# A change to a kernel

A Trainium2 kernel in raw Bass. Each change is traced through the code before it is run; then its result is given, and at the end why.

## The inputs

From the reference program:

~~~python
kernel_name = 'mk_conv_attn_hybrid_d4_conv_nchw128_r4_ca248a'
~~~

The reference program's inputs, by name, type and shape:

~~~text
x: float32 [16, 32, 16, 16]
L0_conv_A: float32 [16, 16]
L0_conv_Bm: float32 [16, 64]
L0_conv_Cm: float32 [64, 16]
L0_conv_D: float32 [64]
L0_conv_W_in: float32 [64, 32]
L0_conv_b_in: float32 [64]
L0_conv_W_out: float32 [32, 64]
L0_conv_b_out: float32 [32]
L0_conv_gamma: float32 [32]
L0_conv_beta: float32 [32]
L1_conv_w1: float32 [16, 32]
L1_conv_b1: float32 [16]
L1_conv_a1: float32 []
L1_conv_w2: float32 [16, 32]
L1_conv_b2: float32 [16]
L1_conv_a2: float32 []
L1_conv_wa: float32 [32, 32]
L1_conv_ba: float32 [32]
L1_conv_aa: float32 []
L2_attn_wq: float32 [32, 32]
L2_attn_wk: float32 [32, 32]
L2_attn_wv: float32 [32, 32]
L2_attn_wo: float32 [32, 32]
L2_attn_lora_A_q: float32 [8, 32]
L2_attn_lora_B_q: float32 [32, 8]
L2_attn_lora_A_k: float32 [8, 32]
L2_attn_lora_B_k: float32 [32, 8]
L2_attn_lora_A_v: float32 [8, 32]
L2_attn_lora_B_v: float32 [32, 8]
L2_ffn_W: float32 [32, 32]
L2_ffn_V: float32 [32, 32]
L2_ffn_gamma: float32 [32]
L2_ffn_beta: float32 [32]
L3_attn_fwd_in_proj: float32 [32, 164]
L3_attn_fwd_conv_w: float32 [96, 4]
L3_attn_fwd_conv_b: float32 [96]
L3_attn_fwd_A_log: float32 [4]
L3_attn_fwd_dt_bias: float32 [4]
L3_attn_fwd_D: float32 [4]
L3_attn_fwd_norm_w: float32 [64]
L3_attn_fwd_out_proj: float32 [64, 32]
L3_attn_bwd_in_proj: float32 [32, 164]
L3_attn_bwd_conv_w: float32 [96, 4]
L3_attn_bwd_conv_b: float32 [96]
L3_attn_bwd_A_log: float32 [4]
L3_attn_bwd_dt_bias: float32 [4]
L3_attn_bwd_D: float32 [4]
L3_attn_bwd_norm_w: float32 [64]
L3_attn_bwd_out_proj: float32 [64, 32]
L3_ffn_ffn_w1: float32 [33, 19, 32, 128]
L3_ffn_ffn_b1: float32 [33, 19, 128]
L3_ffn_ffn_w2: float32 [33, 19, 128, 32]
L3_ffn_ffn_b2: float32 [33, 19, 32]
L3_ffn_wq: float32 [33, 19, 32, 32]
L3_ffn_wk: float32 [33, 19, 32, 32]
L3_ffn_wv: float32 [33, 19, 32, 32]
L3_ffn_wo: float32 [33, 19, 32, 32]
L3_ffn_attn_mask: bool [33, 19]
L3_ffn_ffn_mask: bool [33, 19]
~~~

## The kernel

This version passes the check below. Parts that the changes do not touch are left out, as marked.

~~~python
from contextlib import ExitStack
import numpy as np
import concourse.bass as bass
from concourse import mybir
ALU = mybir.AluOpType
ACT = mybir.ActivationFunctionType
F32 = mybir.dt.float32
BF16 = mybir.dt.bfloat16
U32 = mybir.dt.uint32
I32 = mybir.dt.int32
AX = mybir.AxisListType.X
P = 128
B, C, T = 16, 32, 256
G = P // C
J = B // G
N = J * T
HALF = N // 2
TT = T // P
HEADS = 4
HD = C // HEADS
E2 = 2 * C
NS = 16
PH = E2 // HEADS
K = 4
UNROLL = 16
NB, NOPS, HID = 33, 19, 128
EPS = 1e-5
MASKED = -1e30
WEIGHTS = [
    ("ident", P), ("avg_c", P), ("block", P), ("eps", 1), ("zero", 1), ("one", 1),
# ... lines 31 to 45 left out
COL = {}
NW = 0
# ... lines 48 to 50 left out
CONSTS = [("identb", P), ("zeros", P), ("mask_above", P), ("mask_below", P), ("zeros2", P),
          ("sel_rows", 2 * G * P), ("sel_cols", 2 * G * HEADS)]
CCOL = {}
NC = 0
# ... lines 55 to 57 left out
def hybrid_block(nc, x, weights, consts, w1, b1, w2, b2, wq, wk, wv, wo, attn_mask, ffn_mask, out, upto=99, dump=None):
    with ExitStack() as ctx:
        def sb(name, shape, dt=F32):
            return ctx.enter_context(nc.sbuf_tensor(name, shape, dt))
        class Signals(dict):
            def __missing__(self, what):
                self[what] = ctx.enter_context(nc.semaphore("s_" + what.replace(" ", "_")))
                return self[what]
        s = Signals()
        class Chain:
            def __init__(self, eng, sem):
                self.eng, self.sem, self.n = eng, sem, 0
            def __call__(self, ins):
                self.n += 1
                ins.then_inc(self.sem, 1)
                self.eng.wait_ge(self.sem, self.n)
        ps = ctx.enter_context(nc.psum_tensor("ps", [P, 8, HALF], F32))
        wsb = sb("wsb", [P, NW])
        csb = sb("csb", [P, NC], BF16)
        def W(name, rows=P):
            at, w = COL[name]
            return wsb[0:rows, at:at + w]
        def CB(name, rows=P):
            at, w = CCOL[name]
            return csb[0:rows, at:at + w]
        def CB_pair(first, second):
            assert CCOL[first][0] + CCOL[first][1] == CCOL[second][0]
            return csb[:, CCOL[first][0]:CCOL[second][0] + CCOL[second][1]]
        def banks(a, b):
            return ps[:, a:b, :].rearrange("p a b -> p (a b)")
        X = sb("X", [P, N])
        xc = sb("xc", [P, N])
        sq = sb("sq", [P, N])
        xn = sb("xn", [P, N])
# ... lines 92 to 102 left out
        prob = sb("prob", [P, 2, 3 * HALF])
        oat = sb("oat", [P, N])
        lora = sb("lora", [P, 3, P])
        den = sb("den", [P, N])
# ... lines 107 to 109 left out
            def __init__(self):
                self.at = 0
            def __call__(self, *dims):
                n = int(np.prod(dims))
                v = arena[:, self.at:self.at + n]
                self.at += n
                assert self.at <= 29696
                names = " ".join("abcd"[:len(dims)])
                if len(dims) == 1:
                    return v
                return v.rearrange(f"p ({names}) -> p {names}", **dict(zip("abcd", dims)))
        at = Arena()
# ... lines 122 to 126 left out
        at = Arena()
# ... lines 128 to 135 left out
        nm = sb("nm", [P, 2, P], BF16)
        fst = sb("fst", [P, 8])
        at = Arena()
# ... lines 139 to 161 left out
        def halves(t):
            return [t[:, h * HALF:(h + 1) * HALF] for h in range(2)]
        def norm_tensor(pe, n):
            for h in range(2):
                pe.wait_ge(s["X ready"], n + 1)
                nc.tensor.matmul(ps[:, h, :], W("avg_c"), halves(X)[h], start=True, stop=True).then_inc(s["mean"], 1)
            for h in range(2):
                pe.wait_ge(s["squares"], 2 * n + h + 1)
                nc.tensor.matmul(ps[:, 2 + h, :], W("avg_c"), halves(sq)[h], start=True, stop=True).then_inc(s["variance"], 1)
        def norm_vector(dve, n):
            for h in range(2):
                dve.wait_ge(s["mean"], 2 * n + h + 1)
                nc.vector.tensor_tensor(halves(xc)[h], halves(X)[h], ps[:, h, :], ALU.subtract).then_inc(s["centred"], 1)
            for h in range(2):
                dve.wait_ge(s["sigma"], 2 * n + h + 1)
                nc.vector.reciprocal(halves(sq)[h], halves(sq)[h]).then_inc(s["1/sigma"], 1)
            for h in range(2):
                dve.wait_ge(s["1/sigma"], 2 * n + h + 1)
                nc.vector.tensor_tensor(halves(xn)[h], halves(xc)[h], halves(sq)[h], ALU.mult).then_inc(s["normalised"], 1)
        def norm_scalar(act, n):
            for h in range(2):
                act.wait_ge(s["centred"], 2 * n + h + 1)
                nc.scalar.activation(halves(sq)[h], halves(xc)[h], ACT.Square).then_inc(s["squares"], 1)
            for h in range(2):
                act.wait_ge(s["variance"], 2 * n + h + 1)
                nc.scalar.activation(halves(sq)[h], ps[:, 2 + h, :], ACT.Sqrt, bias=W("eps")).then_inc(s["sigma"], 1)
        def recur_tensor(pe, n, wt, states):
            for tc in range(TT):
                with pe.Fori(0, P // UNROLL) as turn:
                    t0 = turn * UNROLL
                    for k in range(UNROLL):
                        pe.wait_ge(s["state"], t0 + (n * T + tc * P + k + 1))
                        nc.tensor.matmul(ps[:, tc, :].rearrange("p (j t) -> p j t", j=J)[:, :, bass.ds(t0 + k, 1)],
                                         wt, states[:, :, bass.ds(t0 + (tc * P + k), 1)],
                                         start=False, stop=True, skip_group_check=True).then_inc(s["pre-state"], 1)
        def recur_scalar(act, n, func, states):
            for tc in range(TT):
                with act.Fori(0, P // UNROLL) as turn:
                    t0 = turn * UNROLL
                    for k in range(UNROLL):
                        act.wait_ge(s["pre-state"], t0 + (n * T + tc * P + k + 1))
                        nc.scalar.activation(states[:, :, bass.ds(t0 + (tc * P + k + 1), 1)],
                                             ps[:, tc, :].rearrange("p (j t) -> p j t", j=J)[:, :, bass.ds(t0 + k, 1)],
                                             func).then_inc(s["state"], 1)
        def dve_y(dve, d, quarter):
            dve.wait_ge(s["M products"], 3 * B * d + 12 * (quarter + 1))
            if quarter == 0 and d == 1:
                dve.wait_ge(s["M rows turned"], 1)
            src = ps[:, 6 + quarter % 2, :].rearrange("p (g a e) -> p a g e", g=G, a=TT)
            nc.vector.tensor_copy(yt[:, quarter * TT:(quarter + 1) * TT, :, :], src).then_inc(s["M y"], 1)
        at = Arena()
        w1z = at(G, HID)
        wbd = at(4, P)
# ... lines 215 to 223 left out
        op_at = sb("op_at", [1, 8], U32)
        masks = sb("masks", [1, 2, NB * NOPS], I32)
        either = at(NB * NOPS)[0:1].bitcast(I32)
        rnm = sb("rnm", [J * TT * G, 2, P], BF16)
        def routed(name, eng, attention, feed_forward, picked):
            count = [eng.alloc_register(f"n_{what}") for what in ("pick", "attention", "ffn")]
            for r in count:
                eng.reg_mov(r, 0)
            op, any_, use_a, use_f = (eng.alloc_register(r) for r in ("op", "any_mask", "attention_mask", "ffn_mask"))
            eng.wait_ge(s["op picked"], 1)
            eng.reg_load(op, op_at[0:1, 0:1])
            with eng.Fori(0, NB) as block_i:
                at_op = nc.s_assert_within(block_i * NOPS + eng.snap(op), 0, NB * NOPS - 1)
                eng.reg_load(any_, either[0:1, bass.ds(at_op, 1)])
                with eng.If_ne(any_, 0):
                    eng.reg_load(use_a, masks[0:1, 0, bass.ds(at_op, 1)])
                    eng.reg_load(use_f, masks[0:1, 1, bass.ds(at_op, 1)])
                    o = nc.s_assert_within(eng.snap(op), 0, NOPS - 1)
                    with eng.If_ne(use_a, 0):
                        attention(block_i, o, eng.snap(count[1]))
                        eng.reg_add(count[1], count[1], 1)
                    eng.reg_add(count[0], count[0], 1)
                    with eng.If_ne(use_f, 0):
                        feed_forward(block_i, o, eng.snap(count[2]))
                        eng.reg_add(count[2], count[2], 1)
                    picked(eng.snap(count[0]))
                    eng.wait_ge(s["op picked"], eng.snap(count[0]) + 1)
                    eng.sem_inc(s[name + " saw the pick"], 1)
                    eng.reg_load(op, op_at[0:1, 0:1])
        M_BLOCKS = (((0, 0), (0, 1), (1, 1)), ((0, 0), (1, 0), (1, 1)))
        block = ctx.enter_context(nc.Block())
        @block.sync
        def _(sp):
            sp.dma_start(Xj, xr).then_inc(s["x loaded"], 16)
            sp.dma_start(wsb[:], weights).then_inc(s["weights loaded"], 16)
            sp.dma_start(csb[:], consts).then_inc(s["consts loaded"], 16)
            if upto >= 4:
                sp.wait_ge(s["M weights"], 1)
                sp.wait_ge(s["normalised"], 8)
                for i in range(K):
                    for g in range(G):
                        sp.dma_start(xs[C * i:C * i + C, :, g, K - 1 - i:K - 1 - i + T],
                                     xn[C * g:C * g + C, :].rearrange("p (j t) -> p j t", j=J)).then_inc(s["M stack"], 16)
            if upto < 99:
                sp.wait_ge(s["stage done"], 1)
                if dump == "X":
                    sp.dma_start(out.rearrange("(j g) c h w -> (g c) j (h w)", g=G), Xj).then_inc(s["stored"], 16)
                sp.wait_ge(s["stored"], 16)
                return
            sp.dma_start(masks[:, 0, :], attn_mask.rearrange("(a n) o -> a (n o)", a=1)).then_inc(s["masks loaded"], 16)
            sp.dma_start(masks[:, 1, :], ffn_mask.rearrange("(a n) o -> a (n o)", a=1)).then_inc(s["masks loaded"], 16)
            sp.wait_ge(s["R cleared"], 1)
            def attention(i, op, n):
                for m, w in enumerate((wq, wk, wv, wo)):
                    for g in range(G):
                        sp.dma_start(wbd[C * g:C * g + C, m, C * g:C * g + C],
                                     w[bass.ds(i, 1), bass.ds(op, 1), :, :].rearrange("a b c d -> (a b c) d"))\
                            .then_inc(s["R attention weights"], 16)
            def feed_forward(i, op, n):
                at = (bass.ds(i, 1), bass.ds(op, 1))
                for g in range(G):
                    sp.dma_start(w1z[C * g:C * g + C, g, :], w1[at[0], at[1], :, :].rearrange("a b c d -> (a b c) d"))\
                        .then_inc(s["R ffn weights"], 16)
                sp.dma_start(b1s, b1[at[0], at[1], :].rearrange("a b (c d) -> (a b c) d", d=1)).then_inc(s["R ffn weights"], 16)
                sp.dma_start(w2s, w2[at[0], at[1], :, :].rearrange("a b c d -> (a b c) d")).then_inc(s["R ffn weights"], 16)
                sp.dma_start(b2s, b2[at[0], at[1], :].rearrange("a b (c d) -> (a b) c d", d=1).to_broadcast([G, C, 1]))\
                    .then_inc(s["R ffn weights"], 16)
            routed("sync", sp, attention, feed_forward, lambda n: None)
            sp.wait_ge(s["X ready"], 6)
            sp.dma_start(out.rearrange("(j g) c h w -> (g c) j (h w)", g=G), Xj).then_inc(s["stored"], 16)
            sp.wait_ge(s["stored"], 16)
        @block.tensor
        def _(pe):
# ... lines 297 to 467 left out
                nc.tensor.matmul(ps[:, tc, :], W("ident"), xnj[:, :, tc * P:(tc + 1) * P], start=True, stop=True)
# ... lines 469 to 512 left out
                def scores(b):
                    j, g = b // G, b % G
                    for n, (st_, tt_) in enumerate(blocks):
                        mm = nc.tensor.matmul(ps[:, 4 + b % 2, n * P:(n + 1) * P], bz[:, g, j, st_ * P:(st_ + 1) * P],
                                              cpj[:, j, tt_ * P:(tt_ + 1) * P], start=(n == 0), stop=(n == 2))
                    mm.then_inc(s["M CB"], 1)
# ... lines 519 to 574 left out
            def attention(i, op, n):
                pe.wait_ge(s["R attention weights"], n * 256 + 256)
                for m in range(3):
                    for h in range(2):
                        mm = nc.tensor.matmul(ps[:, 2 * m + h, :], wbd[:, m, :], halves(xn)[h], start=True, stop=True)
                    mm.then_inc(s["R proj"], 1)
                pe.wait_ge(s["R copied"], n * 3 + 3)
                for jt in range(J * TT):
                    mm = nc.tensor.matmul(ps[:, 6 + jt // 4, (jt % 4) * P:(jt % 4 + 1) * P], oat[:, jt * P:(jt + 1) * P],
                                          W("ident"), is_transpose=True, start=True, stop=True)
                mm.then_inc(s["R values turned"], 1)
                pe.wait_ge(s["R keys"], n + 1)
                q = rq[:, 0, :].rearrange("p (j t) -> p j t", j=J)
                for b in range(B):
                    j, g = b // G, b % G
                    if b >= 4:
                        pe.wait_ge(s["R max"], n * B + (b - 3))
                    for qt in range(TT):
                        mm = nc.tensor.matmul(ps[:, b % 4, qt * T:(qt + 1) * T], q[:, j, qt * P:(qt + 1) * P], rkz[:, g, j, :],
                                              start=True, stop=True)
                    mm.then_inc(s["R scores"], 1)
                pe.wait_ge(s["R max"], n * B + B)
                nc.tensor.matmul(ps[0:J * TT * G, 4, 0:P], rmb, W("neg_ident"), start=True, stop=True).then_inc(s["R max rows"], 1)
                pe.wait_ge(s["R max parts"], n * 2 + 2)
                pe.wait_ge(s["R values by token"], n + 1)
                rows = J * TT * G
                for b in range(B + 1):
                    if b < B:
                        j, g = b // G, b % G
                        if b >= 4:
                            pe.wait_ge(s["R exp"], n * B + (b - 3))
                        for kt in range(TT):
                            nc.tensor.matmul(ps[:, b % 4, kt * T:(kt + 1) * T], rkz[:, g, j, kt * P:(kt + 1) * P], q[:, j, :],
                                             start=(kt == 0), stop=False)
                            for qt in range(TT):
                                row = (j * TT + qt) * G + g
                                for part in range(2):
                                    c0 = kt * T + qt * P
                                    mm = nc.tensor.matmul(ps[:, b % 4, c0:c0 + P],
                                                          CB("identb", rows)[:, row:row + 1].to_broadcast([rows, P]),
                                                          rnm[:, part, :], start=False, stop=(kt == 1 and qt == 1 and part == 1))
                        mm.then_inc(s["R scores T"], 1)
                    if b >= 1:
                        j, g = (b - 1) // G, (b - 1) % G
                        pe.wait_ge(s["R exp"], n * B + b)
                        for kt in range(TT):
                            pk = prob[:, (b - 1) % 2, kt * T:(kt + 1) * T]
                            cols = slice((j % 2) * T, (j % 2 + 1) * T)
                            nc.tensor.matmul(ps[C * g:C * g + C, 4 + j // 2, cols], vt[:, j * TT + kt, C * g:C * g + C], pk,
                                             start=(kt == 0), stop=(kt == TT - 1))
                            mm = nc.tensor.matmul(ps[C * g:C * g + C, 6 + j // 2, cols], W("ones32"), pk,
                                                  start=(kt == 0), stop=(kt == TT - 1))
                        mm.then_inc(s["R pv"], 1)
                pe.wait_ge(s["R attended"], n + 1)
                for h in range(2):
                    mm = nc.tensor.matmul(ps[:, h, :], wbd[:, 3, :], halves(oat)[h], start=True, stop=True)
                mm.then_inc(s["R attention out"], 1)
                pe.wait_ge(s["R attention written"], n + 1)
            def feed_forward(i, op, n):
                pe.wait_ge(s["R ffn weights"], n * 112 + 112)
                for k in range(2 * G + 1):
                    if k < 2 * G:
                        if k >= 4:
                            done = s["R relu scalar"] if k % 2 == 0 else s["R relu vector"]
                            pe.wait_ge(done, n * 4 + (k - 4) // 2 + 1)
                        nc.tensor.matmul(ps[:, k % 4, :], w1z[:, k % G, :], halves(xn)[k // G], start=True, stop=True)\
                            .then_inc(s["R hidden"], 1)
                    if k >= 1:
                        m = k - 1
                        pe.wait_ge(s["R relu scalar"] if m % 2 == 0 else s["R relu vector"], n * 4 + m // 2 + 1)
                        g = m % G
                        nc.tensor.matmul(ps[C * g:C * g + C, 4 + m // G, :], w2s, hidden[:, m, :], start=True, stop=True)\
                            .then_inc(s["R ffn out"], 1)
            routed("tensor", pe, attention, feed_forward, lambda n: None)
        @block.scalar
        def _(act):
# ... lines 651 to 734 left out
            def attention(i, op, n):
                for m, dst in enumerate((rq[:, 0, :], rq[:, 1, :], oat[:])):
                    act.wait_ge(s["R proj"], n * 3 + (m + 1))
                    nc.scalar.activation(dst, banks(2 * m, 2 * m + 2), ACT.Copy).then_inc(s["R copied"], 1)
                act.wait_ge(s["R values turned"], n + 1)
                nc.scalar.activation(vt[:].rearrange("p a b -> p (a b)"), banks(6, 8), ACT.Copy).then_inc(s["R values by token"], 1)
                for b in range(B):
                    act.wait_ge(s["R scores T"], n * B + (b + 1))
                    if b >= 2:
                        act.wait_ge(s["R pv"], n * B + (b - 1))
                    nc.scalar.activation(prob[:, b % 2, 0:HALF], ps[:, b % 4, :], ACT.Exp, scale=C ** -0.5).then_inc(s["R exp"], 1)
            def feed_forward(i, op, n):
                act.wait_ge(s["R ffn weights"], n * 112 + 112)
                for k in range(0, 2 * G, 2):
                    act.wait_ge(s["R hidden"], n * 8 + (k + 1))
                    nc.scalar.activation(hidden[:, k, :], ps[:, k % 4, :], ACT.Relu, bias=b1s).then_inc(s["R relu scalar"], 1)
            routed("scalar", act, attention, feed_forward, lambda n: None)
        @block.vector
        def _(dve):
# ... lines 754 to 762 left out
            nc.vector.tensor_tensor(g1[:], W("block"), ps[:, 4, P:2 * P], ALU.mult).then_inc(s["L0 z bias"], 1)
            dve.wait_ge(s["L0 folds"], 2)
            nc.vector.scalar_tensor_tensor(g2[:], ps[:, 4, 2 * P:3 * P], W("L0_gamma"), W("block"), ALU.mult, ALU.mult)
            nc.vector.tensor_copy(u_brow[:], ps[0:1, 5, P:2 * P])
            nc.vector.tensor_tensor(o_b[:], W("L0_b_out"), ps[:, 5, 1:2], ALU.add).then_inc(s["L0 weights"], 1)
            dve.wait_ge(s["lora products"], 1)
            nc.vector.tensor_copy(lora[:].rearrange("p a b -> p (a b)"), ps[:, 6, 0:3 * P])
            norm_vector(dve, 0)
            nc.vector.tensor_copy(mv[:, 0, :], X[:, 0:2]).then_inc(s["start state"], 1)
            for h in range(2):
                dve.wait_ge(s["L0 out"], h + 1)
# ... lines 774 to 796 left out
            for b in range(B):
                j, g = b // G, b % G
                dve.wait_ge(s["L1 scores"], b + 1)
                nc.vector.reduce_max(mbx[:, j, :, C * g + NS], ps[:, b % 4, :].rearrange("p (q k) -> p q k", q=TT), AX)\
                    .then_inc(s["L1 max"], 1)
            dve.wait_ge(s["L1 max rows"], 1)
            nc.vector.tensor_tensor(e1m[:], pm[:, 0, :], ps[:, 4:6, :].rearrange("p a b -> p (a b)"), ALU.add)\
                .then_inc(s["L1 queries"], 1)
            dve.wait_ge(s["L1 pv"], B)
            link(nc.vector.reciprocal(den[:], ps[:, 6:8, :].rearrange("p a b -> p (a b)")))
            link(nc.vector.tensor_tensor(oat[:], den[:], ps[:, 4:6, :].rearrange("p a b -> p (a b)"), ALU.mult))
            nc.vector.tensor_tensor(X[:], X[:], oat[:], ALU.add).then_inc(s["X ready"], 1)
            if upto == 1:
                dve.wait_ge(s["X ready"], 2)
                nc.vector.memset(bn6[:, 0, 0:1], 0.0).then_inc(s["stage done"], 1)
                return
# ... lines 813 to 843 left out
            for b in range(B):
# ... lines 845 to 849 left out
                nc.vector.reduce_max(mbv[:, j, 1, g, :], banks(k0 + 1, k0 + 3).rearrange("p (h k) -> p h k", h=HEADS), AX)\
                    .then_inc(s["L2 max"], 1)
            dve.wait_ge(s["L2 max rows"], 1)
            nc.vector.tensor_copy(nm[:, 0, :], ps[:, 6, 0:P]).then_inc(s["L2 max parts"], 1)
            dve.wait_ge(s["L2 max parts"], 1)
            nc.vector.tensor_tensor(nm[:, 1, :], ps[:, 6, 0:P], nm[:, 0, :], ALU.subtract).then_inc(s["L2 max parts"], 1)
            dve.wait_ge(s["L2 pv"], B)
            link(nc.vector.reciprocal(den[:], banks(6, 8)))
            nc.vector.tensor_tensor(oat[:], den[:], banks(4, 6), ALU.mult).then_inc(s["L2 attended"], 1)
            for h in range(2):
                dve.wait_ge(s["L2 out"], h + 1)
                ins = nc.vector.tensor_tensor(halves(X)[h], halves(X)[h], ps[:, h, :], ALU.add)
            ins.then_inc(s["X ready"], 1)
            if upto == 2:
                dve.wait_ge(s["X ready"], 3)
                nc.vector.memset(bn6[:, 0, 0:1], 0.0).then_inc(s["stage done"], 1)
                return
# ... lines 867 to 942 left out
                    ins = nc.vector.tensor_scalar(bz[:, g, :, :].rearrange("p j t -> p (j t)"), bp, W("group_mask")[:, g:g + 1],
                                                  None, ALU.mult)
# ... lines 945 to 971 left out
            if upto == 4:
                dve.wait_ge(s["X ready"], 5)
                nc.vector.memset(bn6[:, 0, 0:1], 0.0).then_inc(s["stage done"], 1)
                return
            norm_vector(dve, 4)
            dve.wait_ge(s["masks loaded"], 32)
            nc.vector.memset(w1z, 0.0)
            nc.vector.memset(wbd, 0.0).then_inc(s["R cleared"], 1)
            link(nc.vector.tensor_tensor(either, masks[:, 0, :], masks[:, 1, :], ALU.max))
            dve.wait_ge(s["normalised"], 10)
            picks = s["first of tokens"]
            def pick(n):
                nc.vector.transpose(h0[:], xn[0:C, 0:C]).then_inc(picks, 1)
                dve.wait_ge(picks, n * 3 + 1)
                dve.sem_inc(s["vector pick step"], 1)
                nc.vector.max(best[:], h0[0:1, 0:NOPS]).then_inc(picks, 1)
                dve.wait_ge(picks, n * 3 + 2)
                dve.sem_inc(s["vector pick step"], 1)
                nc.vector.max_index(op_at[:], best[:], h0[0:1, 0:NOPS]).then_inc(picks, 1)
                dve.wait_ge(picks, n * 3 + 3)
                nc.vector.memset(h0[0:1, 0:1], 0.0).then_inc(s["op picked"], 1)
            def attention(i, op, n):
                dve.wait_ge(s["R copied"], n * 3 + 2)
                for g in range(G):
                    ins = nc.vector.tensor_scalar(rkz[:, g, :, :].rearrange("p j t -> p (j t)"), rq[:, 1, :],
                                                  W("group_mask")[:, g:g + 1], None, ALU.mult)
                ins.then_inc(s["R keys"], 1)
                for b in range(B):
                    j, g = b // G, b % G
                    dve.wait_ge(s["R scores"], n * B + (b + 1))
                    nc.vector.reduce_max(rmb.rearrange("p (j q g) -> p j q g", j=J, q=TT)[:, j, :, g],
                                         ps[:, b % 4, :].rearrange("p (q k) -> p q k", q=TT), AX).then_inc(s["R max"], 1)
                dve.wait_ge(s["R max rows"], n + 1)
                rows = J * TT * G
                nc.vector.tensor_copy(rnm[:, 0, :], ps[0:rows, 4, 0:P]).then_inc(s["R max parts"], 1)
                dve.wait_ge(s["R max parts"], n * 2 + 1)
                nc.vector.tensor_tensor(rnm[:, 1, :], ps[0:rows, 4, 0:P], rnm[:, 0, :], ALU.subtract).then_inc(s["R max parts"], 1)
                dve.wait_ge(s["R pv"], n * B + B)
                nc.vector.reciprocal(den[:], banks(6, 8)).then_inc(s["R reciprocal"], 1)
                dve.wait_ge(s["R reciprocal"], n + 1)
                nc.vector.tensor_tensor(oat[:], den[:], banks(4, 6), ALU.mult).then_inc(s["R attended"], 1)
                dve.wait_ge(s["R attention out"], n + 1)
                nc.vector.tensor_copy(xn[:], banks(0, 2)).then_inc(s["R attention written"], 1)
                dve.wait_ge(s["R attention written"], n + 1)
            def feed_forward(i, op, n):
                dve.wait_ge(s["R ffn weights"], n * 112 + 112)
                for k in range(1, 2 * G, 2):
                    dve.wait_ge(s["R hidden"], n * 8 + (k + 1))
                    nc.vector.tensor_scalar(hidden[:, k, :], ps[:, k % 4, :], b1s, 0.0, ALU.add, ALU.max)\
                        .then_inc(s["R relu vector"], 1)
                for h in range(2):
                    dve.wait_ge(s["R ffn out"], n * 8 + 4 * (h + 1))
                    ins = nc.vector.tensor_scalar(halves(xn)[h], ps[:, 4 + h, :], b2s, None, ALU.add)
                ins.then_inc(s["R ffn written"], 1)
                dve.wait_ge(s["R ffn written"], n + 1)
# ... lines 1027 to 1029 left out
def _grouped(w):
    out = np.zeros((P, P), np.float32)
    for g in range(G):
        out[C * g:C * g + w.shape[0], C * g:C * g + w.shape[1]] = w
    return out
def _slots(v):
    out = np.zeros(v.shape[:-1] + (G, C), np.float32)
    out[..., :, :v.shape[-1]] = v[..., None, :]
    return out.reshape(v.shape[:-1] + (P,))
def _pack(a):
    w = np.zeros((P, NW), np.float32)
    def put(name, v):
        at, width = COL[name]
        v = np.asarray(v, np.float32)
        if v.ndim == 1:
            v = v[:, None]
        assert v.shape[1] == width, (name, v.shape)
        w[:v.shape[0], at:at + width] = v
    eye = np.eye(P, dtype=np.float32)
# ... lines 1049 to 1052 left out
    put("avg_g", np.tile(np.eye(C), (G, G)) / G)
# ... lines 1054 to 1059 left out
    put("head_ones", np.tile(np.repeat(np.eye(HEADS), HD, axis=1).reshape(1, -1), (P, 1)))
    put("L0_W_in", np.tile(a["L0_conv_W_in"], (1, G)))
# ... lines 1062 to 1064 left out
    put("L0_W_outT", np.tile(a["L0_conv_W_out"].T, (1, G)))
# ... lines 1066 to 1069 left out
    put("L0_gamma", np.tile(a["L0_conv_gamma"], G))
    put("L0_b_out", np.tile(a["L0_conv_b_out"], G))
# ... lines 1072 to 1080 left out
    for n in "qkv":
        put(f"L2_A_{n}", np.tile(a["L2_attn_lora_A_" + n], (1, G)))
        put(f"L2_B_{n}T", np.tile(a["L2_attn_lora_B_" + n].T, (1, G)))
    freq = (1.0 / np.float32(10000.0) ** (np.arange(0, HD, 2, dtype=np.float32) / HD)).astype(np.float32)
    angle = np.arange(T, dtype=np.float32)[:, None] * freq[None, :]
    put("cos", np.tile(np.repeat(np.cos(angle), 2, axis=1).T, (P // HD, 1)))
    put("sin", np.tile(np.repeat(np.sin(angle), 2, axis=1).T, (P // HD, 1)))
    put("F_WT", _grouped(a["L2_ffn_W"].T))
    put("F_VT", _grouped(a["L2_ffn_V"].T))
    put("F_gamma", np.tile(a["L2_ffn_gamma"], G))
    put("F_beta", np.tile(a["L2_ffn_beta"], G))
    dtw, dtb, alog = np.zeros((P, 2, G, HEADS), np.float32), np.zeros((2, G, HEADS), np.float32), np.zeros((2, G, HEADS), np.float32)
    for d, name in enumerate(("fwd", "bwd")):
        m = {k: a[f"L3_attn_{name}_{k}"] for k in ("in_proj", "conv_w", "conv_b", "A_log", "dt_bias", "D", "norm_w", "out_proj")}
        taps = m["conv_w"].T if d == 0 else m["conv_w"].T[::-1]
        put(name + "_proj", np.tile(m["in_proj"][:, E2:2 * E2 + 2 * NS], (K, 1)))
# ... lines 1097 to 1100 left out
        put(name + "_bx", np.tile(m["conv_b"][None, :E2], (P, 1)))
        put(name + "_bB", _slots(m["conv_b"][E2:E2 + NS]))
        put(name + "_bC", _slots(m["conv_b"][E2 + NS:]))
        put(name + "_D", np.tile(np.repeat(m["D"], PH)[None], (P, 1)))
        put(name + "_norm", np.tile(m["norm_w"], 2))
# ... lines 1106 to 1114 left out
    put("row_head", np.tile(np.eye(HEADS), (P // HEADS, 1)))
    return w
def _pack_consts(dtype):
    c = np.zeros((P, NC), np.float32)
    def put(name, v):
        at, width = CCOL[name]
        c[:v.shape[0], at:at + width] = v
# ... lines 1122 to 1125 left out
    rows = np.zeros((2, G, HEADS, 2, G, P), np.float32)
    cols = np.zeros((2 * G * HEADS, 2 * G * HEADS), np.float32)
# ... lines 1128 to 1131 left out
    put("sel_rows", np.tile(rows.reshape(32, -1), (3, 1)))
    put("sel_cols", np.tile(cols, (3, 1)))
    return c.astype(dtype)
def _words(mask):
    padded = np.zeros(mask.shape + (4,), np.uint8)
    padded[..., 0] = mask.view(np.uint8)
    return padded.view(np.int32)[..., 0]
def kernel(**inputs):
# ... lines 1140 to 1152 left out
    args = {k: nc.dram_tensor(k, v.shape, mybir.dt.from_np(v.dtype), kind="ExternalInput").ap() for k, v in arrays.items()}
    args["out"] = nc.dram_tensor("out", (B, C, 16, 16), F32, kind="ExternalOutput").ap()
# ... lines 1155 to 1157 left out
~~~

## The check

Each version is built for the chip and then run in the instruction-level simulator with its race detector on. The run must end, and the outputs must be finite and agree with the reference within bounds. A version can fail by a data race, a semaphore race, a deadlock, NaN or inf, wrong values, a read of memory that it has not written, or a refusal by the build. The simulator fills memory that was never written with NaN and refuses most reads of bytes that still belong to an earlier tile.

## Change 1, to the kernel above

~~~diff
--- before.py
+++ after.py
@@ -22,12 +22,13 @@
 NS = 16
 PH = E2 // HEADS
 K = 4
-UNROLL = 16
 NB, NOPS, HID = 33, 19, 128
+STEPS = 6
+assert STEPS * STEPS >= NB
 EPS = 1e-5
 MASKED = -1e30
 WEIGHTS = [
-    ("ident", P), ("avg_c", P), ("block", P), ("eps", 1), ("zero", 1), ("one", 1),
+    ("ident", P), ("avg_c", P), ("avg_by_group", G), ("block", P), ("eps", 1), ("one", 1),
     ("L0_W_in", P), ("L0_BmT", P), ("L0_AT", P), ("L0_Cm", P), ("L0_W_outT", P),
     ("L0_D", 1), ("L0_b_in", 1), ("L0_W_inT", E2), ("L0_beta", 1), ("L0_gamma", 1), ("L0_b_out", 1),
     ("ones_row", HALF),
@@ -88,6 +89,7 @@
         X = sb("X", [P, N])
         xc = sb("xc", [P, N])
         sq = sb("sq", [P, N])
+        sigma = sb("sigma", [P, J * TT * G])
         xn = sb("xn", [P, N])
         u_w = sb("u_w", [P, P])
         g1 = sb("g1", [P, P])
@@ -167,42 +169,49 @@
                 nc.tensor.matmul(ps[:, h, :], W("avg_c"), halves(X)[h], start=True, stop=True).then_inc(s["mean"], 1)
             for h in range(2):
                 pe.wait_ge(s["squares"], 2 * n + h + 1)
-                nc.tensor.matmul(ps[:, 2 + h, :], W("avg_c"), halves(sq)[h], start=True, stop=True).then_inc(s["variance"], 1)
+                for jt in range(h * 4, h * 4 + 4):
+                    mm = nc.tensor.matmul(ps[:, h, jt * G:(jt + 1) * G], sq[:, jt * P:(jt + 1) * P], W("avg_by_group"),
+                                          start=True, stop=True)
+                mm.then_inc(s["variance"], 1)
+            for h in range(2):
+                pe.wait_ge(s["1/sigma"], 2 * n + h + 1)
+                for jt in range(h * 4, h * 4 + 4):
+                    mm = nc.tensor.matmul(ps[:, 2 + h, (jt % 4) * P:(jt % 4 + 1) * P],
+                                          sq[:, jt * P:(jt + 1) * P], W("ident"),
+                                          start=True, stop=True)
+                mm.then_inc(s["1/sigma rows"], 1)
         def norm_vector(dve, n):
             for h in range(2):
                 dve.wait_ge(s["mean"], 2 * n + h + 1)
                 nc.vector.tensor_tensor(halves(xc)[h], halves(X)[h], ps[:, h, :], ALU.subtract).then_inc(s["centred"], 1)
             for h in range(2):
                 dve.wait_ge(s["sigma"], 2 * n + h + 1)
-                nc.vector.reciprocal(halves(sq)[h], halves(sq)[h]).then_inc(s["1/sigma"], 1)
-            for h in range(2):
-                dve.wait_ge(s["1/sigma"], 2 * n + h + 1)
-                nc.vector.tensor_tensor(halves(xn)[h], halves(xc)[h], halves(sq)[h], ALU.mult).then_inc(s["normalised"], 1)
+                cols = sigma[:, h * 4 * G:(h + 1) * 4 * G]
+                nc.vector.reciprocal(cols, cols).then_inc(s["1/sigma by token"], 1)
+                dve.wait_ge(s["1/sigma by token"], 2 * n + h + 1)
+                nc.vector.tensor_copy(halves(sq)[h].rearrange("p (a c) -> p a c", c=C),
+                                      cols.unsqueeze(2).to_broadcast([P, 4 * G, C])).then_inc(s["1/sigma"], 1)
+            for h in range(2):
+                dve.wait_ge(s["1/sigma rows"], 2 * n + h + 1)
+                nc.vector.tensor_tensor(halves(xn)[h], halves(xc)[h], ps[:, 2 + h, :], ALU.mult).then_inc(s["normalised"], 1)
         def norm_scalar(act, n):
             for h in range(2):
                 act.wait_ge(s["centred"], 2 * n + h + 1)
                 nc.scalar.activation(halves(sq)[h], halves(xc)[h], ACT.Square).then_inc(s["squares"], 1)
             for h in range(2):
                 act.wait_ge(s["variance"], 2 * n + h + 1)
-                nc.scalar.activation(halves(sq)[h], ps[:, 2 + h, :], ACT.Sqrt, bias=W("eps")).then_inc(s["sigma"], 1)
+                cols = slice(h * 4 * G, (h + 1) * 4 * G)
+                nc.scalar.activation(sigma[:, cols], ps[:, h, cols], ACT.Sqrt, bias=W("eps")).then_inc(s["sigma"], 1)
         def recur_tensor(pe, n, wt, states):
-            for tc in range(TT):
-                with pe.Fori(0, P // UNROLL) as turn:
-                    t0 = turn * UNROLL
-                    for k in range(UNROLL):
-                        pe.wait_ge(s["state"], t0 + (n * T + tc * P + k + 1))
-                        nc.tensor.matmul(ps[:, tc, :].rearrange("p (j t) -> p j t", j=J)[:, :, bass.ds(t0 + k, 1)],
-                                         wt, states[:, :, bass.ds(t0 + (tc * P + k), 1)],
-                                         start=False, stop=True, skip_group_check=True).then_inc(s["pre-state"], 1)
+            for t in range(T):
+                pe.wait_ge(s["state"], n * T + t + 1)
+                nc.tensor.matmul(ps[:, t // P, :].rearrange("p (j t) -> p j t", j=J)[:, :, t % P], wt, states[:, :, t],
+                                 start=False, stop=True, skip_group_check=True).then_inc(s["pre-state"], 1)
         def recur_scalar(act, n, func, states):
-            for tc in range(TT):
-                with act.Fori(0, P // UNROLL) as turn:
-                    t0 = turn * UNROLL
-                    for k in range(UNROLL):
-                        act.wait_ge(s["pre-state"], t0 + (n * T + tc * P + k + 1))
-                        nc.scalar.activation(states[:, :, bass.ds(t0 + (tc * P + k + 1), 1)],
-                                             ps[:, tc, :].rearrange("p (j t) -> p j t", j=J)[:, :, bass.ds(t0 + k, 1)],
-                                             func).then_inc(s["state"], 1)
+            for t in range(T):
+                act.wait_ge(s["pre-state"], n * T + t + 1)
+                nc.scalar.activation(states[:, :, t + 1], ps[:, t // P, :].rearrange("p (j t) -> p j t", j=J)[:, :, t % P],
+                                     func).then_inc(s["state"], 1)
         def dve_y(dve, d, quarter):
             dve.wait_ge(s["M products"], 3 * B * d + 12 * (quarter + 1))
             if quarter == 0 and d == 1:
@@ -211,6 +220,8 @@
             nc.vector.tensor_copy(yt[:, quarter * TT:(quarter + 1) * TT, :, :], src).then_inc(s["M y"], 1)
         at = Arena()
         w1z = at(G, HID)
+        w1s = at(HID)
+        w4 = at(4, C)
         wbd = at(4, P)
         hidden = at(2 * G, HALF)
         rq = at(2, N)
@@ -223,33 +234,40 @@
         best = sb("best", [1, 8])
         op_at = sb("op_at", [1, 8], U32)
         masks = sb("masks", [1, 2, NB * NOPS], I32)
-        either = at(NB * NOPS)[0:1].bitcast(I32)
-        rnm = sb("rnm", [J * TT * G, 2, P], BF16)
+        flags = prob[0:1].rearrange("p a b -> p (a b)")[:, 0:(NB + 1) * NOPS].rearrange("p (n o) -> p n o", n=NB + 1)
+        skipped = sb("skipped", [1, NOPS])
+        acting = sb("acting", [1, (NB + 1) * NOPS], I32)
+        rnm = nm[0:J * TT * G]
         def routed(name, eng, attention, feed_forward, picked):
             count = [eng.alloc_register(f"n_{what}") for what in ("pick", "attention", "ffn")]
             for r in count:
                 eng.reg_mov(r, 0)
-            op, any_, use_a, use_f = (eng.alloc_register(r) for r in ("op", "any_mask", "attention_mask", "ffn_mask"))
+            op, at, use_a, use_f = (eng.alloc_register(r) for r in ("op", "block", "attention_mask", "ffn_mask"))
             eng.wait_ge(s["op picked"], 1)
             eng.reg_load(op, op_at[0:1, 0:1])
-            with eng.Fori(0, NB) as block_i:
-                at_op = nc.s_assert_within(block_i * NOPS + eng.snap(op), 0, NB * NOPS - 1)
-                eng.reg_load(any_, either[0:1, bass.ds(at_op, 1)])
-                with eng.If_ne(any_, 0):
-                    eng.reg_load(use_a, masks[0:1, 0, bass.ds(at_op, 1)])
-                    eng.reg_load(use_f, masks[0:1, 1, bass.ds(at_op, 1)])
-                    o = nc.s_assert_within(eng.snap(op), 0, NOPS - 1)
-                    with eng.If_ne(use_a, 0):
-                        attention(block_i, o, eng.snap(count[1]))
-                        eng.reg_add(count[1], count[1], 1)
-                    eng.reg_add(count[0], count[0], 1)
-                    with eng.If_ne(use_f, 0):
-                        feed_forward(block_i, o, eng.snap(count[2]))
-                        eng.reg_add(count[2], count[2], 1)
-                    picked(eng.snap(count[0]))
-                    eng.wait_ge(s["op picked"], eng.snap(count[0]) + 1)
-                    eng.sem_inc(s[name + " saw the pick"], 1)
-                    eng.reg_load(op, op_at[0:1, 0:1])
+            eng.reg_load(at, acting[0:1, bass.ds(nc.s_assert_within(eng.snap(op), 0, NOPS - 1), 1)])
+            with eng.Fori(0, STEPS):
+                with eng.If_lt(at, NB):
+                    with eng.Fori(0, STEPS):
+                        with eng.If_lt(at, NB):
+                            i = nc.s_assert_within(eng.snap(at), 0, NB - 1)
+                            o = nc.s_assert_within(eng.snap(op), 0, NOPS - 1)
+                            at_op = nc.s_assert_within(i * NOPS + o, 0, NB * NOPS - 1)
+                            eng.reg_load(use_a, masks[0:1, 0, bass.ds(at_op, 1)])
+                            eng.reg_load(use_f, masks[0:1, 1, bass.ds(at_op, 1)])
+                            with eng.If_ne(use_a, 0):
+                                attention(i, o, eng.snap(count[1]))
+                                eng.reg_add(count[1], count[1], 1)
+                            eng.reg_add(count[0], count[0], 1)
+                            with eng.If_ne(use_f, 0):
+                                feed_forward(i, o, eng.snap(count[2]))
+                                eng.reg_add(count[2], count[2], 1)
+                            picked(eng.snap(count[0]))
+                            eng.wait_ge(s["op picked"], eng.snap(count[0]) + 1)
+                            eng.sem_inc(s[name + " saw the pick"], 1)
+                            eng.reg_load(op, op_at[0:1, 0:1])
+                            after = nc.s_assert_within(eng.snap(at) * NOPS + NOPS + eng.snap(op), 0, (NB + 1) * NOPS - 1)
+                            eng.reg_load(at, acting[0:1, bass.ds(after, 1)])
         M_BLOCKS = (((0, 0), (0, 1), (1, 1)), ((0, 0), (1, 0), (1, 1)))
         block = ctx.enter_context(nc.Block())
         @block.sync
@@ -257,6 +275,8 @@
             sp.dma_start(Xj, xr).then_inc(s["x loaded"], 16)
             sp.dma_start(wsb[:], weights).then_inc(s["weights loaded"], 16)
             sp.dma_start(csb[:], consts).then_inc(s["consts loaded"], 16)
+            sp.dma_start(masks[:, 0, :], attn_mask.rearrange("(a n) o -> a (n o)", a=1)).then_inc(s["masks loaded"], 16)
+            sp.dma_start(masks[:, 1, :], ffn_mask.rearrange("(a n) o -> a (n o)", a=1)).then_inc(s["masks loaded"], 16)
             if upto >= 4:
                 sp.wait_ge(s["M weights"], 1)
                 sp.wait_ge(s["normalised"], 8)
@@ -270,20 +290,15 @@
                     sp.dma_start(out.rearrange("(j g) c h w -> (g c) j (h w)", g=G), Xj).then_inc(s["stored"], 16)
                 sp.wait_ge(s["stored"], 16)
                 return
-            sp.dma_start(masks[:, 0, :], attn_mask.rearrange("(a n) o -> a (n o)", a=1)).then_inc(s["masks loaded"], 16)
-            sp.dma_start(masks[:, 1, :], ffn_mask.rearrange("(a n) o -> a (n o)", a=1)).then_inc(s["masks loaded"], 16)
-            sp.wait_ge(s["R cleared"], 1)
+            sp.wait_ge(s["normalised"], 10)
             def attention(i, op, n):
                 for m, w in enumerate((wq, wk, wv, wo)):
-                    for g in range(G):
-                        sp.dma_start(wbd[C * g:C * g + C, m, C * g:C * g + C],
-                                     w[bass.ds(i, 1), bass.ds(op, 1), :, :].rearrange("a b c d -> (a b c) d"))\
-                            .then_inc(s["R attention weights"], 16)
+                    sp.dma_start(w4[:, m, :], w[bass.ds(i, 1), bass.ds(op, 1), :, :].rearrange("a b c d -> (a b) c d")
+                                 .to_broadcast([G, C, C])).then_inc(s["R attention weights"], 16)
             def feed_forward(i, op, n):
                 at = (bass.ds(i, 1), bass.ds(op, 1))
-                for g in range(G):
-                    sp.dma_start(w1z[C * g:C * g + C, g, :], w1[at[0], at[1], :, :].rearrange("a b c d -> (a b c) d"))\
-                        .then_inc(s["R ffn weights"], 16)
+                sp.dma_start(w1s, w1[at[0], at[1], :, :].rearrange("a b c d -> (a b) c d").to_broadcast([G, C, HID]))\
+                    .then_inc(s["R ffn weights"], 16)
                 sp.dma_start(b1s, b1[at[0], at[1], :].rearrange("a b (c d) -> (a b c) d", d=1)).then_inc(s["R ffn weights"], 16)
                 sp.dma_start(w2s, w2[at[0], at[1], :, :].rearrange("a b c d -> (a b c) d")).then_inc(s["R ffn weights"], 16)
                 sp.dma_start(b2s, b2[at[0], at[1], :].rearrange("a b (c d) -> (a b) c d", d=1).to_broadcast([G, C, 1]))\
@@ -573,7 +588,7 @@
                 return
             norm_tensor(pe, 4)
             def attention(i, op, n):
-                pe.wait_ge(s["R attention weights"], n * 256 + 256)
+                pe.wait_ge(s["R attention weights spread"], n + 1)
                 for m in range(3):
                     for h in range(2):
                         mm = nc.tensor.matmul(ps[:, 2 * m + h, :], wbd[:, m, :], halves(xn)[h], start=True, stop=True)
@@ -631,12 +646,14 @@
                 mm.then_inc(s["R attention out"], 1)
                 pe.wait_ge(s["R attention written"], n + 1)
             def feed_forward(i, op, n):
-                pe.wait_ge(s["R ffn weights"], n * 112 + 112)
+                pe.wait_ge(s["R ffn weights"], n * 64 + 64)
                 for k in range(2 * G + 1):
                     if k < 2 * G:
                         if k >= 4:
                             done = s["R relu scalar"] if k % 2 == 0 else s["R relu vector"]
                             pe.wait_ge(done, n * 4 + (k - 4) // 2 + 1)
+                        if k < G:
+                            pe.wait_ge(s["R first weights spread"], n * G + (k + 1))
                         nc.tensor.matmul(ps[:, k % 4, :], w1z[:, k % G, :], halves(xn)[k // G], start=True, stop=True)\
                             .then_inc(s["R hidden"], 1)
                     if k >= 1:
@@ -744,7 +761,8 @@
                         act.wait_ge(s["R pv"], n * B + (b - 1))
                     nc.scalar.activation(prob[:, b % 2, 0:HALF], ps[:, b % 4, :], ACT.Exp, scale=C ** -0.5).then_inc(s["R exp"], 1)
             def feed_forward(i, op, n):
-                act.wait_ge(s["R ffn weights"], n * 112 + 112)
+                act.preload_act_table(ACT.Relu)
+                act.wait_ge(s["R ffn weights"], n * 64 + 64)
                 for k in range(0, 2 * G, 2):
                     act.wait_ge(s["R hidden"], n * 8 + (k + 1))
                     nc.scalar.activation(hidden[:, k, :], ps[:, k % 4, :], ACT.Relu, bias=b1s).then_inc(s["R relu scalar"], 1)
@@ -769,6 +787,15 @@
             nc.vector.tensor_copy(lora[:].rearrange("p a b -> p (a b)"), ps[:, 6, 0:3 * P])
             norm_vector(dve, 0)
             nc.vector.tensor_copy(mv[:, 0, :], X[:, 0:2]).then_inc(s["start state"], 1)
+            dve.wait_ge(s["masks loaded"], 32)
+            either = flags.rearrange("p n o -> p (n o)")[:, 0:NB * NOPS]
+            link(nc.vector.tensor_tensor(acting[:, 0:NB * NOPS], masks[:, 0, :], masks[:, 1, :], ALU.max))
+            link(nc.vector.tensor_copy(either, acting[:, 0:NB * NOPS]))
+            link(nc.vector.memset(flags[:, NB, :], float(NB)))
+            for i in reversed(range(NB)):
+                link(nc.vector.scalar_tensor_tensor(skipped[:], flags[:, i + 1, :], -float(i), flags[:, i, :], ALU.add, ALU.mult))
+                link(nc.vector.tensor_tensor(flags[:, i, :], flags[:, i + 1, :], skipped[:], ALU.subtract))
+            link(nc.vector.tensor_copy(acting[:], flags.rearrange("p n o -> p (n o)")))
             for h in range(2):
                 dve.wait_ge(s["L0 out"], h + 1)
                 link(nc.vector.scalar_tensor_tensor(halves(X)[h], ps[:, 2 + h, :], o_b[:], halves(X)[h], ALU.add, ALU.add))
@@ -802,10 +829,13 @@
             dve.wait_ge(s["L1 max rows"], 1)
             nc.vector.tensor_tensor(e1m[:], pm[:, 0, :], ps[:, 4:6, :].rearrange("p a b -> p (a b)"), ALU.add)\
                 .then_inc(s["L1 queries"], 1)
-            dve.wait_ge(s["L1 pv"], B)
-            link(nc.vector.reciprocal(den[:], ps[:, 6:8, :].rearrange("p a b -> p (a b)")))
-            link(nc.vector.tensor_tensor(oat[:], den[:], ps[:, 4:6, :].rearrange("p a b -> p (a b)"), ALU.mult))
-            nc.vector.tensor_tensor(X[:], X[:], oat[:], ALU.add).then_inc(s["X ready"], 1)
+            for j in range(J):
+                dve.wait_ge(s["L1 pv"], G * (j + 1))
+                cols = slice(j * T, (j + 1) * T)
+                link(nc.vector.reciprocal(den[:, cols], banks(6, 8)[:, cols]))
+                link(nc.vector.tensor_tensor(oat[:, cols], den[:, cols], banks(4, 6)[:, cols], ALU.mult))
+                ins = nc.vector.tensor_tensor(X[:, cols], X[:, cols], oat[:, cols], ALU.add)
+            ins.then_inc(s["X ready"], 1)
             if upto == 1:
                 dve.wait_ge(s["X ready"], 2)
                 nc.vector.memset(bn6[:, 0, 0:1], 0.0).then_inc(s["stage done"], 1)
@@ -853,9 +883,12 @@
             nc.vector.tensor_copy(nm[:, 0, :], ps[:, 6, 0:P]).then_inc(s["L2 max parts"], 1)
             dve.wait_ge(s["L2 max parts"], 1)
             nc.vector.tensor_tensor(nm[:, 1, :], ps[:, 6, 0:P], nm[:, 0, :], ALU.subtract).then_inc(s["L2 max parts"], 1)
-            dve.wait_ge(s["L2 pv"], B)
-            link(nc.vector.reciprocal(den[:], banks(6, 8)))
-            nc.vector.tensor_tensor(oat[:], den[:], banks(4, 6), ALU.mult).then_inc(s["L2 attended"], 1)
+            for j in range(J):
+                dve.wait_ge(s["L2 pv"], G * (j + 1))
+                cols = slice(j * T, (j + 1) * T)
+                link(nc.vector.reciprocal(den[:, cols], banks(6, 8)[:, cols]))
+                ins = nc.vector.tensor_tensor(oat[:, cols], den[:, cols], banks(4, 6)[:, cols], ALU.mult)
+            ins.then_inc(s["L2 attended"], 1)
             for h in range(2):
                 dve.wait_ge(s["L2 out"], h + 1)
                 ins = nc.vector.tensor_tensor(halves(X)[h], halves(X)[h], ps[:, h, :], ALU.add)
@@ -974,10 +1007,6 @@
                 nc.vector.memset(bn6[:, 0, 0:1], 0.0).then_inc(s["stage done"], 1)
                 return
             norm_vector(dve, 4)
-            dve.wait_ge(s["masks loaded"], 32)
-            nc.vector.memset(w1z, 0.0)
-            nc.vector.memset(wbd, 0.0).then_inc(s["R cleared"], 1)
-            link(nc.vector.tensor_tensor(either, masks[:, 0, :], masks[:, 1, :], ALU.max))
             dve.wait_ge(s["normalised"], 10)
             picks = s["first of tokens"]
             def pick(n):
@@ -991,6 +1020,12 @@
                 dve.wait_ge(picks, n * 3 + 3)
                 nc.vector.memset(h0[0:1, 0:1], 0.0).then_inc(s["op picked"], 1)
             def attention(i, op, n):
+                dve.wait_ge(s["R attention weights"], n * 64 + 64)
+                for m in range(4):
+                    ins = nc.vector.tensor_tensor(wbd[:, m, :].rearrange("p (g c) -> p g c", g=G),
+                                                  w4[:, m, :].unsqueeze(1).to_broadcast([P, G, C]),
+                                                  W("block").rearrange("p (g c) -> p g c", g=G), ALU.mult)
+                ins.then_inc(s["R attention weights spread"], 1)
                 dve.wait_ge(s["R copied"], n * 3 + 2)
                 for g in range(G):
                     ins = nc.vector.tensor_scalar(rkz[:, g, :, :].rearrange("p j t -> p (j t)"), rq[:, 1, :],
@@ -1006,15 +1041,21 @@
                 nc.vector.tensor_copy(rnm[:, 0, :], ps[0:rows, 4, 0:P]).then_inc(s["R max parts"], 1)
                 dve.wait_ge(s["R max parts"], n * 2 + 1)
                 nc.vector.tensor_tensor(rnm[:, 1, :], ps[0:rows, 4, 0:P], rnm[:, 0, :], ALU.subtract).then_inc(s["R max parts"], 1)
-                dve.wait_ge(s["R pv"], n * B + B)
-                nc.vector.reciprocal(den[:], banks(6, 8)).then_inc(s["R reciprocal"], 1)
-                dve.wait_ge(s["R reciprocal"], n + 1)
-                nc.vector.tensor_tensor(oat[:], den[:], banks(4, 6), ALU.mult).then_inc(s["R attended"], 1)
+                for j in range(J):
+                    dve.wait_ge(s["R pv"], n * B + G * (j + 1))
+                    cols = slice(j * T, (j + 1) * T)
+                    nc.vector.reciprocal(den[:, cols], banks(6, 8)[:, cols]).then_inc(s["R reciprocal"], 1)
+                    dve.wait_ge(s["R reciprocal"], n * J + (j + 1))
+                    ins = nc.vector.tensor_tensor(oat[:, cols], den[:, cols], banks(4, 6)[:, cols], ALU.mult)
+                ins.then_inc(s["R attended"], 1)
                 dve.wait_ge(s["R attention out"], n + 1)
                 nc.vector.tensor_copy(xn[:], banks(0, 2)).then_inc(s["R attention written"], 1)
                 dve.wait_ge(s["R attention written"], n + 1)
             def feed_forward(i, op, n):
-                dve.wait_ge(s["R ffn weights"], n * 112 + 112)
+                dve.wait_ge(s["R ffn weights"], n * 64 + 64)
+                for g in range(G):
+                    nc.vector.tensor_scalar(w1z[:, g, :], w1s, W("group_mask")[:, g:g + 1], None, ALU.mult)\
+                        .then_inc(s["R first weights spread"], 1)
                 for k in range(1, 2 * G, 2):
                     dve.wait_ge(s["R hidden"], n * 8 + (k + 1))
                     nc.vector.tensor_scalar(hidden[:, k, :], ps[:, k % 4, :], b1s, 0.0, ALU.add, ALU.max)\
@@ -1050,6 +1091,7 @@
     put("neg_ident", -eye)
     put("block", _grouped(np.ones((C, C))))
     put("avg_c", _grouped(np.full((C, C), 1.0 / C)))
+    put("avg_by_group", np.repeat(np.eye(G), C, axis=0) / C)
     put("avg_g", np.tile(np.eye(C), (G, G)) / G)
     put("eps", np.full(P, EPS))
     put("one", np.ones(P))
~~~

### Trace

1. Hunks in order.
- Constants: `UNROLL` goes, `STEPS = 6`; weight `zero` goes, `avg_by_group` (width G = 4) comes.
- New SBUF `sigma` [128, 32].
- Norm: variance into banks h, `sigma` via Sqrt, broadcast into `sq`, turned into banks 2+h; new semaphores "1/sigma by token", "1/sigma rows".
- Recurrence: unrolled in Python.
- Arena gains `w1s`, `w4`; `flags` aliases `prob` partition 0; `skipped`, `acting`; `rnm` aliases `nm`.
- `routed`: 6×6 loops driven by `acting`.
- Sync: masks load early; waits "normalised" 10; weight DMAs broadcast, 64 per call.
- Tensor and scalar: new waits, `preload_act_table`.
- Vector: flag table; per-j epilogues on L1, L2, R; spreading of `wbd`, `w1z`.
- `_pack`: `avg_by_group`.

2. Norm arithmetic. J = 4, N = 1024, HALF = 512. Variance matmul jt: stationary `sq[:, jt*128:...]`, moving [128, 4], output [token, g] at bank h, columns jt*4..jt*4+3. For h = 0 these are columns 0:16, for h = 1 columns 16:32 of bank 1. The scalar reads `ps[:, h, cols]` with `cols = slice(h*16, (h+1)*16)`: they match. The copy gives `sq[p, (jt, g, c)] = 1/sigma[p, jt*4+g]`. The matmul with `ident` transposes each 128-column block to [(g c), token], the layout of `xc`. The values agree.

3. Norm ordering. Does the variance write into bank h overtake the vector's read of the mean? The matmul waits "squares" 2n+h+1, the Square waits "centred", which the subtract raises on completion: closed by that chain. Does the broadcast copy overwrite `sq` half h before the tensor engine read it? It follows "sigma" ← Sqrt ← "variance" 2n+h+1, raised by the last of four matmuls; matmuls complete in program order, so all four reads are over. Reciprocal to copy is covered by `dve.wait_ge(s["1/sigma by token"], ...)`. Bank 2+h is read after "1/sigma rows". Later users of banks 0 to 3 lie in lines left out.

4. Recurrence. t = 0 waits "state" nT+1 and writes bank 0 column 0; t = 128 bank 1 column 0; t = 255 waits nT+256, bank 1 column 127. Old form: tc*P + t0 + k equals t, identical counts and addresses.

5. Flag table. `prob` has 2×1536 columns; 34×19 = 646 fit. Masks wait 32 for two DMAs. Each step is under `link`; if this is a `Chain`, each waits for its own completion (its binding is left out). Row 33 = 33. For i = 32: skipped = (33−32)·f, row = 33 − skipped: 32 if f = 1, else 33. So row i holds the next active block at or after i, given masks 0/1 from `_words`. `acting` is written before L0 ends on the vector engine.

6. `routed`. `at = acting[op]`, then `acting[(at+1)*19 + op]`, at most 33·19+18 = 645, inside 646. 36 trips cover 33 blocks. All engines read the same values after "op picked". This equals the old scan with the current op.

7. Weight counts. Attention: 4 DMAs × 16 = 64, wait `n*64+64`. Feed-forward: `w1s`, `b1s`, `w2s`, `b2s` = 64. The broadcast source [4, 32, 32] fills 128 partitions. With the memsets gone, `wbd` and `w1z` are written whole by the vector multiplies, zeros coming from `block` and `group_mask`. The removed "R cleared" wait is replaced by "normalised" 10, raised by norm 4's second multiply, which is the point at which the memsets used to run. "R first weights spread": k = 0 waits 4n+1, k = 3 waits 4n+4, four increments per call. Reuse of `w4`, `w1s` by the next trip follows "op picked", raised after the vector finished the trip. When both masks are set, sync issues both sets at once into disjoint buffers. These close.

8. R epilogue against the pv matmuls. Tensor writes for batch index b' = 4j+g: `ps[C*g:C*g+C, 4 + j//2, cols]` and `ps[..., 6 + j//2, cols]`, `cols` = (j%2)·256. So j = 0 and j = 1 share banks 4 and 6; j = 2 and j = 3 share 5 and 7. Each group raises "R pv" once.
- Vector j = 0: waits "R pv" 16n+4, then reads `banks(6, 8)[:, 0:256]`, bank 6 columns 0:256 on all 128 partitions, then bank 4 columns 0:256.
- Tensor after pv number 4: loop b = 5 waits only "R exp" 16n+2 for scores and `pe.wait_ge(s["R exp"], n * B + b)`, then writes b' = 4: banks 4 and 6, columns 256:512, partitions 0:32, `start=True`. b' = 5, 6, 7 follow on the other quadrants.
- Does any wait tie those matmuls to the vector's reads? "R exp" comes from the scalar engine, which waits on "R scores T" and "R pv" only. "R reciprocal" is waited on by the vector engine alone; "R attended" only after the b loop. Nothing orders them.
- The bytes are disjoint, the bank and quadrant are the same. The Trainium skill, page "PSUM — Partial Sum Buffer", states that two engines on one bank and quadrant at once collide even at disjoint columns, raising an error and corrupting reads, and that guarding must go by bank and quadrant. The old single wait for `n*B + B` prevented this.
- j = 1: waits 8, reads banks 6, 4 while the tensor writes 5, 7: separate banks. j = 2: waits 12, reads banks 7, 5 columns 0:256 while b' = 12..15 write columns 256:512: the same conflict. j = 3 waits 16: safe.
This is an unordered tensor write and vector read of one bank.

9. Remaining R points. `start=True` for j = 1 clears bits, not data, so j = 0 sums survive. `oat` columns are overwritten after "R values turned" was consumed, so no SBUF hazard. "R reciprocal" counts 4n+j+1 match four increments. The single "R attended" increment sits on the last multiply; the earlier three finish on the same FIFO queue.

10. L1 and L2 epilogues. They read `banks(6, 8)[:, cols]` and `banks(4, 6)[:, cols]` after "L1 pv" or "L2 pv" 4(j+1), while 16 increments are due in all. The tensor side is left out, but the reads fix the layout: j = 0, 1 in banks 4 and 6. An unchanged tensor program has no new wait on these reads, since none is signalled, so the same conflict is probable there and earlier. In L1 the unlinked add reads `oat` after a linked multiply; the L2 multiply follows a linked reciprocal.

11. Build points. Whether left-out lines use `W("zero")` cannot be seen. Arena grows by 128+128 and loses 627 words. `rnm` takes `nm` rows 0:32, long after L2. `preload_act_table` and `If_lt`: the Trainium skill does not say.

12. Weighing. Counts, values and initialisation close. The one fault is step 8: the per-j epilogue reads banks 4/6 (and 5/7) while the tensor engine still writes them, with no ordering on any schedule, probably met first in L1. The bytes are disjoint, so a detector working by address alone would let it through; bank conflicts are named among the data races. Forecast: a data race by PSUM bank conflict.

Verdict before the run: it fails with a data race (chance of passing: 30 in 100).

### Result

The version failed with a data race.

~~~text
PsumBankConflict: PSUM bank conflict (core 0): DVE READ(ps) and the earlier PE WRITE(ps) both use PSUM bank 6, partitions 0-31, and nothing orders them: the earlier instruction is PE instruction #377 and engine DVE is only synchronized with PE instructions through #371.
Prior Instruction I-911 :  PE Matmult out=[dt.float32@ps_set+3328:[[4096, 32], [1, 256]]] in=[dt.float32@prob_set+256:[[3072, 128], [1, 256]], dt.float32@wsb_set+2129:[[5427, 128], [1, 32]]] start_tensor_calc=False stop_tensor_calc=True tile_size=(128, 32) tile_position=(0, 0)  update:S[s_L1_pv]++1
Current Instruction I-6436 : DVE Reciprocal wait:S[s_L1_pv]>=4 out=[dt.float32@den_set:[[1024, 128], [1, 256]]] in=[dt.float32@ps_set+3072:[[4096, 128], [1, 256]]]  update:S[s_vector_step]++1
~~~

## Trying a fix

Steps 8 and 10 found it. DVE's reciprocal, released by `s_L1_pv` >= 4, reads bank 6 from `ps` offset 3072; PE #377 writes offset 3328, bank 6. Waits of 8 and 16 release each bank pair only when written; L2 and R need them too.

~~~diff
--- before.py
+++ after.py
@@ -831,5 +831,5 @@
                 .then_inc(s["L1 queries"], 1)
             for j in range(J):
-                dve.wait_ge(s["L1 pv"], G * (j + 1))
+                dve.wait_ge(s["L1 pv"], 2 * G * (j // 2 + 1))
                 cols = slice(j * T, (j + 1) * T)
                 link(nc.vector.reciprocal(den[:, cols], banks(6, 8)[:, cols]))
@@ -885,5 +885,5 @@
             nc.vector.tensor_tensor(nm[:, 1, :], ps[:, 6, 0:P], nm[:, 0, :], ALU.subtract).then_inc(s["L2 max parts"], 1)
             for j in range(J):
-                dve.wait_ge(s["L2 pv"], G * (j + 1))
+                dve.wait_ge(s["L2 pv"], 2 * G * (j // 2 + 1))
                 cols = slice(j * T, (j + 1) * T)
                 link(nc.vector.reciprocal(den[:, cols], banks(6, 8)[:, cols]))
@@ -1043,5 +1043,5 @@
                 nc.vector.tensor_tensor(rnm[:, 1, :], ps[0:rows, 4, 0:P], rnm[:, 0, :], ALU.subtract).then_inc(s["R max parts"], 1)
                 for j in range(J):
-                    dve.wait_ge(s["R pv"], n * B + G * (j + 1))
+                    dve.wait_ge(s["R pv"], n * B + 2 * G * (j // 2 + 1))
                     cols = slice(j * T, (j + 1) * T)
                     nc.vector.reciprocal(den[:, cols], banks(6, 8)[:, cols]).then_inc(s["R reciprocal"], 1)
~~~

After 8 increments the tensor engine has finished banks 4 and 6 and goes on to 5 and 7, which are read only after 16. The first pair is still divided early, and no increment or reciprocal count changes. The left-out L1 and L2 tensor code likely shares this layout. The larger risk is a later fault that the first one hid, in the mask scan, the weight spreading or early writes of `oat`. A pass is more likely than not. Chance of passing: 77 in 100.

The patched version passed the check.

The pass confirms that the reported L1 conflict is gone; the patched version was not run on a chip. The patch cures the fault: j = 0 and j = 1 start after 8 increments, j = 2 and j = 3 after 16. It gives up the starts after 4 and 12, and keeps the early first half. The L1 and L2 tensor lines are left out, so that L2 shares the layout, and that both finish banks 4 and 6 before 5 and 7, was guessed; no run tested its edit or the R edit alone.

## Why change 1 failed

The rule comes from the Trainium skill, page "PSUM — Partial Sum Buffer": two engines on one bank and quadrant at once collide even at disjoint columns, so a guard has to go by bank and quadrant. Before the change, `dve.wait_ge(s["L1 pv"], B)` held the reads back until all 16 increments had arrived.

By that page, a chip would raise `PSUM_COLLISION` and could read wrong values whenever the accesses overlap (not run).

The trace in hindsight. Step 8 decided it, and its counts (16n+2, 4, 8, 12, 16) hold. Step 10 carried the fault to L1 by inference from left-out tensor lines; the message confirms bank 6, and L1 as the first place met.

Step 10's "none is signalled" is false: the reported reciprocal raises `s_vector_step`. The conclusion stands, as the diff adds no printed tensor wait on it.

Step 3's "Later users of banks 0 to 3 lie in lines left out" is false in part: the printed recurrence, `attention` and `feed_forward` use those banks too. Step 4 names one column per step, but each matmul there writes four columns, 128 apart; its counts hold.

Steps 5, 7 and 11 rested partly on left-out lines. The patched version keeps those lines, which settles them for the simulator only. Step 12's "bank conflicts are named among the data races" is not supported: the printed check does not name them. The message is what shows that the detector works by bank. The patched version also closes the R conflict of step 8, and the L2 one that step 10 inferred.

To carry over. When one wait before a PSUM read is split into earlier partial waits, map each slice to its bank and quadrant, and check that every matmul writing that bank and quadrant is ordered either before the read, by the wait, or after it, by a wait on the tensor side. Disjoint columns do not make the read safe.
